# A change to a kernel

A Trainium2 kernel in raw Bass. Each change is traced through the code before it is run; then its result is given, and at the end why.

## The inputs

From the reference program:

~~~python
kernel_name = 'mk_vit_tower_d2_tok_img512_r4_e273f9'
~~~

The reference program's inputs, by name, type and shape:

~~~text
x: float32 [128, 2, 104, 104]
L0_tok_gamma: float32 [10, 104, 104]
L0_tok_beta: float32 [10, 104, 104]
L0_tok_W: float32 [128, 10, 8, 8]
L0_tok_b: float32 [128]
L0_attn_positions: float32 [256, 128]
L0_attn_scales: float32 [256]
L0_attn_values: float32 [256, 128]
L0_attn_W_out: float32 [128, 128]
L0_attn_b_out: float32 [128]
L0_ffn_weight: float32 [128, 128]
L1_ffn_router_w: float32 [64, 128]
L1_ffn_bias: float32 [64]
L1_ffn_shared_w_gate: float32 [2, 64, 128]
L1_ffn_shared_w_up: float32 [2, 64, 128]
L1_ffn_shared_w_down: float32 [2, 128, 64]
L1_ffn_w_gate: float32 [64, 64, 128]
L1_ffn_w_up: float32 [64, 64, 128]
L1_ffn_w_down: float32 [64, 128, 64]
~~~

## The kernel

This version passes the check below. Parts that the changes do not touch are left out, as marked.

~~~python
from contextlib import ExitStack
import concourse.bass as bass
from concourse import mybir
ALU = mybir.AluOpType
ACT = mybir.ActivationFunctionType
AX = mybir.AxisListType
F32 = mybir.dt.float32
BF16 = mybir.dt.bfloat16
I32 = mybir.dt.int32
RMAX = bass.bass_isa.ReduceOp.max
B, CH, S, PATCH, HP = 128, 2, 104, 8, 4
NI = S // PATCH
T = NI * NI
D = 128
# ... lines 15 to 17 left out
TG = 4
GA = -(-T // TG)
NN = 256
# ... lines 21 to 27 left out
NE, F, TOPK = 64, 64, 6
CAP = int(N * TOPK * 2.0 / NE)
CR = -(-CAP // 128) * 128 + 128
ZR = NE * CR
XG = D
XK = D + NE
XB = D + NE + NE // 2
XW = XB + 2
NY = T * TOPK
# ... lines 37 to 39 left out
GSTEPS = ((0, 30), (30, GA))
EARLY = TG * GSTEPS[0][1]
M0 = (TOPK * EARLY - NE + 1) // TG * TG
NT = -(-(TOPK * T + NE - 1) // TG) * TG
Q0, NQ = M0 // TG, NT // TG
QS = -(-(TOPK * EARLY + NE) // TG)
# ... lines 46 to 110 left out
def build(nc, io):
    def dram(name, shape):
        return nc.dram_tensor(name, shape, F32, kind="Internal").ap()
# ... lines 114 to 118 left out
    xed = dram("xed", (ZR + 128, XW))
    out = io["out"].rearrange("b t d -> (b t) d")
    with ExitStack() as ctx:
        def sb(name, shape, dt=F32, c=ctx):
            return c.enter_context(nc.sbuf_tensor(name, shape, dt))
        def sem(name):
            return ctx.enter_context(nc.semaphore(name))
        bank = [ctx.enter_context(nc.psum_tensor(f"bank{i}", [128, 512], F32)) for i in range(4)]
# ... lines 127 to 131 left out
        before = sb("before", [128, 128])
# ... lines 133 to 137 left out
        front(nc, io, sb, bank, wide, dict(
            ident=ident, identb=identb, ones=ones, onesb=onesb, before=before, beforeb=beforeb,
            eps_ln=eps_ln, tenth=tenth, wq=wq, fscale=fscale), h1d, gbd, ytk)
        back(nc, io, sb, sem, bank, wide, dict(
            ident=ident, identb=identb, ones=ones, onesb=onesb, before=before, beforeb=beforeb,
            wq=wq, fscale=fscale, eps_ln=eps_ln), h1d, h3d, h4d, xed, ytk, out)
def front(nc, io, sb0, bank, wide, c, h1d, gbd, ytk):
# ... lines 145 to 148 left out
    with ExitStack() as ctx:
        def sb(name, shape, dt=F32):
            return sb0(name, shape, dt, ctx)
# ... lines 152 to 225 left out
        with nc.Block() as block:
            @block.sync
            def _(sp):
                for i in range(4):
                    w = CH * S * S // 4
                    sp.dma_start(H[:, i * w:(i + 1) * w], io["ximg"][:, i * w:(i + 1) * w]).then_inc(s_img[i], 16)
                for dst, src in ((w5, "w5"), (gam, "gam"), (bet, "bet")):
                    sp.dma_start(dst[:, :, :], io[src]).then_inc(s_w, 16)
                for dst, src in ((tokb, "tokb"), (post, "post"), (valt, "valt"), (wot, "wot"),
                                 (bout, "bout"), (wffn, "wffn")):
                    sp.dma_start(dst[:, :], io[src]).then_inc(s_w, 16)
                sp.dma_start(scb[:, :], io["scales"].partition_broadcast(128)).then_inc(s_w, 16)
# ... lines 238 to 266 left out
            def edges(v, sign, dst, link):
                at = dst
# ... lines 269 to 278 left out
            def weigh(v, link, base, dst):
# ... lines 280 to 283 left out
                link(v.scalar_tensor_tensor(dst, part[:, 31:32], -2.0, part[:, 33:34], ALU.mult, ALU.add))
            @block.vector
            def _(v):
# ... lines 287 to 316 left out
                for k in range(3):
                    src = bank[3][0:1, 0:NN] if k == 0 else psqr[:, :]
                    v.tensor_copy(psq_parts[:, k, :], src).then_inc(s_psp, 1)
                    v.wait_ge(s_psp, k + 1)
                    if k < 2:
                        link(v.tensor_tensor(psqr[:, :], src, psq_parts[:, k, :], ALU.subtract))
# ... lines 323 to 340 left out
            def _(pe):
# ... lines 342 to 344 left out
                for half, (p0, n) in enumerate(((0, 128), (128, T - 128))):
                    for q, src in enumerate((gam, bet)):
                        dst = bank[0][0:n, (2 * half + q) * D:(2 * half + q + 1) * D]
                        for k in range(NCTX):
                            last = pe.matmul(dst, src[:, p0:p0 + n, k], w5[:, k, :], start=(k == 0),
                                             stop=(k == NCTX - 1 and q == 0))
                        if q == 1:
                            last = pe.matmul(dst, ones[0:1, 0:n], tokb[:, :], start=False, stop=True)
                last.then_inc(s_gb, 1)
                for a in range(2):
                    dst = bank[1][:, a * D:(a + 1) * D]
                    pe.matmul(dst, valt[:, a * 128:(a + 1) * 128], wot[:, :], start=True, stop=False)
                    last = pe.matmul(dst, ones[0:1, :], bout[:, :], start=False, stop=True)
# ... lines 358 to 402 left out
        with nc.Block() as block:
            @block.sync
            def _(sp):
                def load(g, slot, rnd):
                    nj = tiles_of(g)
                    after(sp, conv_done, g - 1)
                    sp.dma_start(xs[:, slot, 0:nj, :, :], io["xcol"][:, bass.ds(TG * g, nj), :, :])\
                        .then_inc(xs_in[slot], 16)
                    sp.dma_start(gbx[:, slot, 0:nj * D], gbd[:, bass.ds(TG * D * g, nj * D)])\
                        .then_inc(xs_in[slot], 16)
                def clear(g, slot, rnd):
                    nj = tiles_of(g)
                    sp.dma_start(ytz[:, bass.ds(TG * TOPK * D * g, nj * TOPK * D)].rearrange("p (j n) -> p j n", n=768),
                                 zeros[:, :].unsqueeze(1).to_broadcast([128, nj, 768])).then_inc(yt_zero, 16)
                def store(g, slot, rnd):
                    nj = tiles_of(g)
                    sp.wait_ge(h1_ready, g + 1)
                    sp.dma_start(h1d[:, bass.ds(TG * g, nj), :], tok[:, bass.ds(TG * g, nj), :])\
# ... lines 421 to 427 left out
            def _(p):
                def fold(g, slot, rnd):
                    nj = tiles_of(g)
                    after(p, conv_done, g - 1)
                    for j in range(nj):
                        ins = p.tensor_tensor(
                            weff[:, slot, j, :, :], w5[:, :, :],
                            gam[:, bass.ds(TG * g + j, 1), :].rearrange("p o c -> p (o c)").unsqueeze(2).to_broadcast([128, NCTX, 128]),
                            ALU.mult)
                    ins.then_inc(weff_ready, 1)
                def scale(g, slot, rnd):
# ... lines 439 to 441 left out
                    p.tensor_tensor(lnr[:, 0:nj, :], rr[:, 0:nj, :],
                                    scb[:, :].unsqueeze(1).to_broadcast([128, nj, NN]), ALU.mult).then_inc(rs_ready, 1)
# ... lines 444 to 447 left out
            def _(pe):
                def conv(g, slot, rnd):
# ... lines 450 to 452 left out
                    for j in range(tiles_of(g)):
                        dst = psY[slot][:, j * D:(j + 1) * D]
                        for k in range(NCTX):
                            pe.matmul(dst, xs[:, slot, j, k, :], weff[:, slot, j, k, :], start=(k == 0), stop=False)
                        last = pe.matmul(dst, mstdT[:, :], gbx[:, slot, j * D:(j + 1) * D], start=False, stop=True)
# ... lines 458 to 464 left out
                def cross(g, slot, rnd):
                    pe.wait_ge(xT_ready, g + 1)
                    after(pe, d2_ready, g)
                    for j in range(tiles_of(g)):
                        dst = psD[:, j * NN:(j + 1) * NN]
                        pe.matmul(dst, xT[:, j, :], post[:, :], start=True, stop=False)
                        last = pe.matmul(dst, onesb[0:3, :], psq3[:, :], start=False, stop=True)
# ... lines 472 to 492 left out
            def _(a):
                def copy_h0(g, slot, rnd):
                    a.wait_ge(conv_done, g + 1)
                    nj = tiles_of(g)
                    a.activation(tok[:, bass.ds(TG * g, nj), :], psY[slot][:, 0:nj * D].rearrange("p (j d) -> p j d", d=D),
# ... lines 498 to 539 left out
            def _(v):
                def stats(src, dst6, dst2, nj, done6, done2, g):
                    for j in range(nj):
                        last = v.bn_stats(dst6[:, j, :], src(j))
# ... lines 544 to 549 left out
                def stats0(g, slot, rnd):
                    v.wait_ge(h0_ready, g + 1)
                    stats(lambda j: tok[:, bass.ds(TG * g + j, 1), :].rearrange("p o d -> p (o d)"), bst,
                          lambda j: mv[:, slot, j, :], tiles_of(g), bn0, mv0, g)
                def normalise0(g, slot, rnd):
# ... lines 555 to 559 left out
                    for j in range(nj):
                        last = v.tensor_scalar(xh[:, slot, j, :], tok[:, bass.ds(TG * g + j, 1), :].rearrange("p o d -> p (o d)"),
# ... lines 562 to 596 left out
                def residual(g, slot, rnd):
# ... lines 598 to 602 left out
                    for j in range(nj):
                        t = tok[:, bass.ds(TG * g + j, 1), :].rearrange("p o d -> p (o d)")
                        last = v.scalar_tensor_tensor(t, psO[:, j * D:(j + 1) * D], rz[:, j:j + 1], t, ALU.mult, ALU.add)
                    last.then_inc(h1_ready, 1)
                def stats1(g, slot, rnd):
                    nj = tiles_of(g)
                    v.wait_ge(h1_ready, g + 1)
                    here = tok[:, bass.ds(TG * g, nj), :]
                    v.tensor_reduce(hmax[:, bass.ds(TG * g, nj)], here, AX.X, ALU.max)
                    v.tensor_reduce(hmin[:, bass.ds(TG * g, nj)], here, AX.X, ALU.min)
                    stats(lambda j: tok[:, bass.ds(TG * g + j, 1), :].rearrange("p o d -> p (o d)"), bst1,
                          lambda j: mvs[:, j, :], nj, bn1, mvs_ready, g)
                    v.wait_ge(mvs_ready, g + 1)
                    v.tensor_copy(mv1[:, bass.ds(TG * g, nj), :], mvs[:, 0:nj, :]).then_inc(mv1_ready, 1)
# ... lines 617 to 646 left out
def quantise(v, link, src, scale, tmp, mag, dst):
    link(v.tensor_scalar(tmp, src, scale, FP8_MAX, ALU.mult, ALU.min))
    link(v.tensor_scalar(mag.bitcast(I32), tmp.bitcast(I32), 0x7F800000, None, ALU.bitwise_and))
    link(v.tensor_scalar(mag, mag, MINEXP, ROUND, ALU.max, ALU.mult))
    link(v.scalar_tensor_tensor(tmp, tmp, -FP8_MAX, mag, ALU.max, ALU.add))
    link(v.tensor_tensor(dst, tmp, mag, ALU.subtract))
def rsqrt(v, var, eps, out, xe, half, done, base):
    v.tensor_scalar(xe, var, eps, None, ALU.add).then_inc(done, 1)
    v.wait_ge(done, base + 1)
    v.tensor_scalar(half.bitcast(I32), xe.bitcast(I32), 1, None, ALU.logical_shift_right).then_inc(done, 1)
    v.wait_ge(done, base + 2)
    v.tensor_scalar(out.bitcast(I32), half.bitcast(I32), -1.0, float(0x5F3759DF), ALU.mult, ALU.add).then_inc(done, 1)
    for k in range(3):
        v.wait_ge(done, base + 3 + 3 * k)
        v.tensor_tensor(half, out, out, ALU.mult).then_inc(done, 1)
        v.wait_ge(done, base + 4 + 3 * k)
        v.scalar_tensor_tensor(half, half, -0.5, xe, ALU.mult, ALU.mult).then_inc(done, 1)
        v.wait_ge(done, base + 5 + 3 * k)
        v.scalar_tensor_tensor(out, half, 1.5, out, ALU.add, ALU.mult).then_inc(done, 1)
    v.wait_ge(done, base + RSQRT_STEPS)
RSQRT_STEPS = 12
def back(nc, io, sb0, sem, bank, wide, c, h1d, h3d, h4d, xed, ytk, out):
    ident, identb, ones, onesb = c["ident"], c["identb"], c["ones"], c["onesb"]
    before, beforeb, wq, fscale = c["before"], c["beforeb"], c["wq"], c["fscale"]
    NB = B // 2
    GR = GA
    ES = 4
    C1 = GSTEPS[0][1]
    early = ExitStack()
    def sb(name, shape, dt=F32):
        return sb0(name, shape, dt)
    def sb_early(name, shape, dt=F32):
        return sb0(name, shape, dt, early)
    def entries(engine, table, first, count, top):
        return nc.values_load_multi_w_load_instructions(
            table[0:1, bass.ds(first, count)], engines=[engine], min_val=0, max_val=top,
            skip_runtime_bounds_check_because="the chip computes the table and keeps it within the bounds")[1]
    wgu = sb("wgu", [128, NE, 2 * F])
    wdt = sb("wdt", [F, NE, D])
    rwt = sb("rwt", [128, NE])
    rbias = sb("rbias", [128, NE])
    sgu = sb("sgu", [128, 4 * F])
    sdt = sb("sdt", [128, D])
    zrow = sb("zrow", [128, XW])
    pace = sb("pace", [128, 256])
    h3s = sb("h3s", [128, 4, TG, D])
    xr = sb("xr", [128, 4, TG, XW])
    xrk = xr[:, :, :, :].bitcast(BF16)
# ... lines 695 to 697 left out
    h4 = sb("h4", [128, 2, TG, D])
    eiota = sb("eiota", [NE + 1, 2], I32)
    iiota = sb("iiota", [NE + 1, M0], I32)
    it = sb("it", [NE + 1, M0])
    itin = sb("itin", [NE + 1, M0])
    oh = sb("oh", [NE + 1, M0])
    col = sb("col", [NE + 1, 32])
    coli = sb("coli", [NE, 2], I32)
    diag = sb("diag", [NE, NE])
    tin = sb("tin", [1, NT], I32)
    texp = sb("texp", [1, NT], I32)
# ... lines 709 to 714 stand in the diff
    xe = sb_early("xe", [128, 8])
    sd = sb_early("sd", [128, 8])
    root = sb_early("root", [128, 8])
    ra, rb = root[:, 4:8], root[:, 0:4]
    xq = sb_early("xq", [128, 4, D])
    qmag = sb_early("qmag", [128, 4, D])
    xqb = sb_early("xqb", [128, 4, D], BF16)
    xqT = sb_early("xqT", [128, 4, D], BF16)
    h2 = sb_early("h2", [128, 2, 4, D])
    bstc = sb_early("bstc", [128, 4, 6])
    mvc = sb_early("mvc", [128, 4, 2])
# ... lines 726 to 733 left out
    mvd = sb_early("mvd", [128, TG, 2])
    rc = sb_early("rc", [128, TG])
    xec = sb_early("xec", [128, TG])
    hfc = sb_early("hfc", [128, TG])
    x4T = sb_early("x4T", [128, TG, D])
    lo = sb_early("lo", [128, TG, NE + 2])
    lr = sb_early("lr", [128, TG, NE + 2])
    t8 = sb_early("t8", [128, TG, 8])
    top1 = sb_early("top1", [128, 2, TG])
    slotm = sb_early("slotm", [128, TG, NE])
    valid = sb_early("valid", [128, TG, NE])
# ... lines 745 to 751 stand in the diff
    den = sb_early("den", [128, TG])
    rden = sb_early("rden", [128, TG])
    th = sb_early("th", [128, TG, 2 * F])
    sa = sb_early("sa", [128, TG, 2 * F])
# ... lines 756 to 762 stand in the diff
    hh = sb("hh", [128, 2, TG, F])
    hT = sb("hT", [F, 2, TG, 128])
    yo = sb("yo", [128, ES, TG, D])
    gd = sb("gd", [128, ES, TG])
    idxy = sb("idxy", [128, ES, TG], I32)
# ... lines 768 to 774 stand in the diff
                 "rep_r", "mask_r", "nl_r", "cum_done", "slot_r", "valid_r", "dest0_r", "dest_r", "taken_r",
                 "dk_r", "zk_r", "idx_r", "rank_r", "base_r", "token_r", "ex_r", "em_r", "s6_r", "den_r", "rden_r", "row_r",
                 "th_r", "sa_r", "hs_r", "hst_done", "hsT_r", "sh_done", "h4_r",
                 "first_v", "first_p", "early_v", "early_p", "late_v", "late_p", "tab_ready", "tail_z", "paced",
                 "xet_done", "xeT_r", "geu_done", "the_r", "ae_r", "hh_r", "ht_done", "hT_r", "dn_done", "gd_r", "idxy_r", "yo_r",
                 "add1_r", "add2_r", "add3_r", "ot_r"):
        n[name] = sem(name)
    h1_in = [sem(f"h1_in{i}") for i in range(2)]
    h3_out = [sem(f"h3_out{i}") for i in range(2)]
    h3_in = [sem(f"h3_in{i}") for i in range(4)]
    h4_out = [sem(f"h4_out{i}") for i in range(2)]
    scat = [sem(f"scat{i}") for i in range(4)]
    xin_in = [sem(f"xin_in{i}") for i in range(ES)]
    yo_out = [sem(f"yo_out{i}") for i in range(ES)]
    yg_in = [sem(f"yg_in{i}") for i in range(2)]
    h4_in = [sem(f"h4_in{i}") for i in range(2)]
    ot_out = [sem(f"ot_out{i}") for i in range(2)]
    pQT = bank[0][:, 0:256].bitcast(BF16)
    pF = pX = bank[1]
# ... lines 794 to 803 stand in the diff
    eO = (wide[1][:, 0:512], wide[1][:, 512:1024])
    SP, PE, DVE = mybir.EngineType.SP, mybir.EngineType.PE, mybir.EngineType.DVE
# ... lines 806 to 815 stand in the diff
            p.iota(eiota[:, :], [[0, 2]], base=0, channel_multiplier=1)
            p.iota(tokeni[:, :], [[0, 1]], base=0, channel_multiplier=NY)
            p.iota(iiota[:, :], [[128, M0]], base=0, channel_multiplier=0).then_inc(n["s_c"], 1)
            def scatter(g, slot, rnd):
                nj = tiles_of(g)
                p.wait_ge(n["row_r"], g + 1)
                p.wait_ge(n["rank_r"], g + 1)
                p.wait_ge(n["base_r"], g + 1)
                p.wait_ge(n["idx_r"], g + 1)
                p.nop(nofuse=True)
                for j in range(nj):
                    for k in range(TOPK):
                        p.indirect_dma_start(
                            xed[:, :], bass.IndirectOffsetOnAxis(ap=idxs[:, slot, j, k:k + 1], axis=0),
                            xr[:, slot, j, :], None, bounds_check=ZR - 1, oob_is_err=False).then_inc(scat[slot], 16)
                        after(p, n["paced"], TOPK * TG * g + TOPK * j + k)
                        p.nop(nofuse=True)
                        p.memset(pace[:, :], 0.0).then_inc(n["paced"], 1)
            def spread(q, slot, rnd):
# ... lines 835 to 837 left out
                for j in range(TG):
                    p.indirect_dma_start(
                        ytk[:, :], bass.IndirectOffsetOnAxis(ap=idxy[:, slot, j:j + 1], axis=0),
                        yo[:, slot, j, :], None, bounds_check=128 * NY - 1, oob_is_err=False).then_inc(yo_out[slot], 16)
                    after(p, n["paced"], TOPK * T + TG * q + j)
                    p.nop(nofuse=True)
                    p.memset(pace[:, :], 0.0).then_inc(n["paced"], 1)
            pipeline(p, 0, GR, [(0, scatter)], 4)
            pipeline(p, 0, NQ, [(0, spread)], ES)
        @block.sync
        def _(sp):
            def load_h1(g, slot, rnd):
                after(sp, n["h2_r"], g - 1)
                src = h1d[bass.ds(2 * g, 2), :, :].rearrange("b t d -> t b d")
                sp.dma_start(h1s[:, slot, 0:4:2, :], src[0:HALF[0]]).then_inc(h1_in[slot], 16)
                sp.dma_start(h1s[0:HALF[1], slot, 1:4:2, :], src[HALF[0]:T]).then_inc(h1_in[slot], 16)
            def store_h3(g, slot, rnd):
                sp.wait_ge(n["h3_r"], g + 1)
# ... lines 856 to 868 stand in the diff
                for p in range(2):
                    stored = 3 * rnd + (last - p) // 2 + 1
                    sp.wait_ge(h3_out[p], 32 * (min(stored, NB // 2) if isinstance(stored, int) else stored))
                after(sp, n["h4_r"], g - 3)
                sp.dma_start(h3s[:, slot, 0:nj, :],
                             h3d[bass.ds(TG * 128 * g, nj * 128), :].rearrange("(j p) d -> p j d", p=128))\
                    .then_inc(h3_in[slot], 16)
            def store_h4(g, slot, rnd):
                nj = tiles_of(g)
                sp.wait_ge(n["h4_r"], g + 1)
                sp.dma_start(h4d[bass.ds(TG * 128 * g, nj * 128), :].rearrange("(j p) d -> p j d", p=128),
                             h4[:, slot, 0:nj, :]).then_inc(h4_out[slot], 16)
            braid(sp, 0, place_of(GR + 2, LATE - 1) + 1, LATE - 1,
                  [('b', 0, load_h1), ('b', 3, store_h3), ('r', 3, halves(store_h4)), ('r', 0, load_h3)], 0, GR)
            def load_rows(q, slot, rnd):
                rows = entries(SP, tin, TG * q, TG, ZR)
                after(sp, n["xet_done"], q - ES + 1)
                after(sp, n["idxy_r"], q - ES + 1)
                for j, row in enumerate(rows):
                    sp.dma_start(xin[:, slot, j, :], xed[bass.ds(row, 128), :]).then_inc(xin_in[slot], 16)
            def load_y(g, slot, rnd):
                nj = tiles_of(g)
                after(sp, n["ot_r"], g - 1)
                sp.dma_start(yg[:, slot, 0:nj, :, :],
                             ytk[:, :].rearrange("(p t k) d -> p t k d", p=128, k=TOPK)[:, bass.ds(TG * g, nj), :, :])\
                    .then_inc(yg_in[slot], 16)
                sp.dma_start(h4s[:, slot, 0:nj, :],
                             h4d[bass.ds(TG * 128 * g, nj * 128), :].rearrange("(j p) d -> p j d", p=128))\
                    .then_inc(h4_in[slot], 16)
            def store_out(g, slot, rnd):
                nj = tiles_of(g)
                sp.wait_ge(n["ot_r"], g + 1)
                sp.dma_start(out[bass.ds(TG * 128 * g, nj * 128), :].rearrange("(j p) d -> p j d", p=128),
                             ot[:, slot, 0:nj, :]).then_inc(ot_out[slot], 16)
            def scattered_up_to(groups):
                for k in range(4):
                    sp.wait_ge(scat[k], 16 * TOPK * sum(tiles_of(g) for g in range(k, groups, 4)))
            def spread_up_to(stop):
# ... lines 907 to 913 stand in the diff
                for row in entries(SP, ttail, e, 4, ZR - 128):
# ... lines 915 to 920 stand in the diff
            sp.wait_ge(h4_out[1], 16 * (GR // 2))
            move_sums = [(0, load_y), (2, store_out)]
            weave(sp, SUMS, NQ, NQ, rows, ES, SUMS, move_sums, NS)
            spread_up_to(NQ)
            pipeline(sp, 0, GR, move_sums, begin=NS)
            sp.wait_ge(ot_out[0], 16 * (-(-GR // 2)))
# ... lines 927 to 934 stand in the diff
                for j in range(4):
                    last = pe.transpose(pQT[:, j * D:(j + 1) * D], xqb[:, j, :], identb[:, :])
                last.then_inc(n["qt_done"], 1)
            def ffn(g, slot, rnd):
                pe.wait_ge(n["xqT_r"], g + 1)
                after(pe, n["xnT_r"], g)
                for j in range(4):
                    last = pe.matmul(pF[:, j * D:(j + 1) * D], xqT[:, j, :], wq[:, :], start=True, stop=True)
                last.then_inc(n["ffn_done"], 1)
            def turn_x(g, slot, rnd):
                pe.wait_ge(n["xn_r"], g + 1)
# ... lines 946 to 951 left out
            def scores(g, slot, rnd):
                pe.wait_ge(n["xnT_r"], g + 1)
                after(pe, n["e_r"], 2 * g)
                for i in range(2):
                    for h, m in enumerate(HALF):
                        dst = (pS0, pS1)[h][0:m, 256 * i:256 * i + T]
                        last = pe.matmul(dst, xnT[:, i, 128 * h:128 * h + m], xnT[:, i, 0:T], start=True, stop=True)
# ... lines 959 to 966 left out
                            last = pe.matmul(pP[0:m, 256 * i + D * h:256 * i + D * h + D], e[0:m2, i, 128 * h:128 * h + m],
                                      xn[0:m2, slot, 2 * i + h2_, :], start=(h2_ == 0), stop=(h2_ == 1))
                last.then_inc(n["pv_done"], 1)
            def turn_r(g, slot, rnd):
                pe.wait_ge(n["x4_r"], g + 1)
                after(pe, n["h4_r"], g)
                for j in range(tiles_of(g)):
                    last = pe.transpose(rA[:, j * 128:(j + 1) * 128], xr[:, slot, j, 0:D], ident[:, :])
                last.then_inc(n["x4t_done"], 1)
            def route(g, slot, rnd):
                nj = tiles_of(g)
# ... lines 978 to 983 stand in the diff
                last.then_inc(n["lo_done"], 1)
                after(pe, n["hs_r"], g)
                for j in range(nj):
                    last = pe.matmul(rC[:, j * 128:(j + 1) * 128], x4T[:, j, :], sgu[:, 0:2 * F], start=True, stop=True)
                last.then_inc(n["gate_done"], 1)
            def shared_up(g, slot, rnd):
                pe.wait_ge(n["sa_r"], g + 1)
                for j in range(tiles_of(g)):
                    last = pe.matmul(rC[:, j * 128:(j + 1) * 128], x4T[:, j, :], sgu[:, 2 * F:4 * F],
                                     start=True, stop=True)
                last.then_inc(n["up_done"], 1)
            def count(g, slot, rnd):
# ... lines 996 to 998 left out
                for j in range(nj):
                    dst = rB[:, 256 + j * NE:256 + (j + 1) * NE]
                    for i in range(j + 1):
                        pe.matmul(dst, beforeb[:, :] if i == j else onesb[:, :], mask[:, i, :],
# ... lines 1003 to 1006 left out
            def turn_h(g, slot, rnd):
                pe.wait_ge(n["hs_r"], g + 1)
                for j in range(tiles_of(g)):
                    last = pe.transpose(rA[:, j * 128:(j + 1) * 128], hs[:, j, :], ident[:, :])
                last.then_inc(n["hst_done"], 1)
            def shared_down(g, slot, rnd):
                pe.wait_ge(n["hsT_r"], g + 1)
                for j in range(tiles_of(g)):
                    last = pe.matmul(rA[:, j * D:(j + 1) * D], hsT[:, j, :], sdt[:, :], start=True, stop=True)
                last.then_inc(n["sh_done"], 1)
            def turn_e(q, slot, rnd):
                pe.wait_ge(xin_in[slot], 64 * (rnd + 1))
                after(pe, n["xeT_r"], q - 1)
                for j in range(TG):
                    last = pe.transpose(eT_[slot % 2][:, j * 128:(j + 1) * 128], xin[:, slot, j, 0:D], ident[:, :])
                last.then_inc(n["xet_done"], 1)
            def up(q, slot, rnd):
# ... lines 1024 to 1027 left out
                for j, e in enumerate(experts):
                    last = pe.matmul(eG[slot % 2][:, j * 128:(j + 1) * 128], xeT[:, slot % 2, j, :],
                                     wgu[:, bass.ds(e, 1), :].rearrange("p o f -> p (o f)"), start=True, stop=True)
# ... lines 1031 to 1038 left out
            def down(q, slot, rnd):
# ... lines 1040 to 1043 left out
                for j, e in enumerate(experts):
                    last = pe.matmul(eO[slot % 2][:, j * D:(j + 1) * D], hT[:, slot % 2, j, :],
                                     wdt[:, bass.ds(e, 1), :].rearrange("p o f -> p (o f)"), start=True, stop=True)
# ... lines 1047 to 1050 left out
            def lists_early():
# ... lines 1052 to 1056 left out
                for step, src in ((3, oh), (4, itin)):
                    pe.wait_ge(n["early_v"], step)
                    for i, w in enumerate(range(0, M0, 512)):
                        m = min(512, M0 - w)
                        last = pe.matmul((rA, rC)[i][0:1, 0:m], ones[0:NE + 1, 0:1], src[:, w:w + m],
                                         start=True, stop=True)
                    last.then_inc(n["early_p"], 1)
            def lists_late():
# ... lines 1065 to 1072 left out
                for part in range(3):
                    pe.wait_ge(n["late_v"], 3 + part)
                    pe.matmul(rA[0:1, 0:m], ones[0:NE + 1, 0:1], oh[:, 0:m], start=(part == 0), stop=(part == 2))
                    pe.matmul(rC[0:1, 0:m], ones[0:NE + 1, 0:1], itin[:, 0:m], start=(part == 0), stop=(part == 2))\
                        .then_inc(n["late_p"], 1)
            def stage(a, b, span):
                braid(pe, *span, [('r', 1, halves(count)), ('r', 1, halves(shared_up)), ('b', 1, turn_x),
                                  ('b', 1, scores), ('b', 0, turn_q), ('b', 0, ffn), ('r', 1, halves(turn_h)),
                                  ('r', 1, halves(shared_down)), ('b', 1, mix), ('r', 0, turn_r),
                                  ('r', 0, halves(route))], a, b)
            first_rows()
            stage(*GSTEPS[0], SPAN[0])
            lists_early()
# ... lines 1086 to 1091 stand in the diff
            def copy_q(g, slot, rnd):
                a.wait_ge(n["qt_done"], g + 1)
                after(a, n["ffn_done"], g)
                a.activation(xqT[:, :, :].rearrange("p j d -> p (j d)"), pQT, ACT.Copy)\
                    .then_inc(n["xqT_r"], 1)
            def copy_x(g, slot, rnd):
                a.wait_ge(n["xt_done2"], g + 1)
                after(a, n["s_done"], g)
                a.activation(xnT[:, :, 0:T], pX[:, :].rearrange("p (i t) -> p i t", i=2)[:, :, 0:T], ACT.Copy)\
                    .then_inc(n["xnT_r"], 1)
            def expo(g, slot, rnd):
                a.wait_ge(n["s_done"], g + 1)
                after(a, n["pv_done"], g)
                after(a, n["rzb_r"], g - 1)
                for h, (e, ps, m) in enumerate(((e0, pS0, HALF[0]), (e1, pS1, HALF[1]))):
                    for i in range(2):
                        last = a.activation(e[0:m, i, 0:T], ps[0:m, 256 * i:256 * i + T], ACT.Exp, scale=SCALE,
                                            accum_out=zsum[0:m, slot, 2 * i + h:2 * i + h + 1])
                    last.then_inc(n["e_r"], 1)
            def roots(s_, slot, rnd):
                if not isinstance(s_, int) or s_ < NB:
                    a.wait_ge(n["xea_r"], s_ + 1)
# ... lines 1114 to 1120 stand in the diff
                after(a, n["up_done"], g)
                a.activation(x4T[:, 0:nj, :].rearrange("p j d -> p (j d)"), rA[:, 0:nj * 128], ACT.Copy)\
                    .then_inc(n["x4T_r"], 1)
            def tanh(g, slot, rnd):
                nj = tiles_of(g)
                a.wait_ge(n["gate_done"], g + 1)
                after(a, n["sa_r"], g)
                a.activation(th[:, 0:nj, :], rC[:, 0:nj * 128].rearrange("p (j f) -> p j f", j=nj),
                             ACT.Tanh, scale=0.5).then_inc(n["th_r"], 1)
            def probs(g, slot, rnd):
                a.wait_ge(n["nl_r"], g + 1)
# ... lines 1132 to 1136 left out
            def copy_h(g, slot, rnd):
# ... lines 1138 to 1140 left out
                a.activation(hsT[:, 0:nj, :].rearrange("p j d -> p (j d)"), rA[:, 0:nj * 128], ACT.Copy)\
# ... lines 1142 to 1152 left out
            def copy_y(q, slot, rnd):
                a.wait_ge(n["dn_done"], q + 1)
                a.wait_ge(n["gd_r"], q + 1)
                if not isinstance(q, int) or q >= ES:
                    a.wait_ge(yo_out[slot], 16 * TG * rnd)
                for j in range(TG):
                    last = a.activation(yo[:, slot, j, :], eO[slot % 2][:, j * D:(j + 1) * D], ACT.Copy,
                                        scale=gd[:, slot, j:j + 1])
                last.then_inc(n["yo_r"], 1)
            for span, (s0, s1) in zip(SPAN, GSTEPS):
                braid(a, *span, [('r', 1, halves(tanh)), ('b', 0, roots), ('r', 1, probs), ('b', 1, copy_x), ('b', 1, expo),
                                 ('b', 0, copy_q), ('r', 1, halves(copy_h)), ('r', 0, halves(copy_x4))], s0, s1)
# ... lines 1165 to 1174 stand in the diff
                last.then_inc(n[done6], 1)
                v.wait_ge(n[done6], g + 1)
                v.nop(nofuse=True)
                for j in range(nj):
                    last = v.bn_aggr(dst2[:, j, :], dst6[:, j, :])
                last.then_inc(n[done2], 1)
                v.wait_ge(n[done2], g + 1)
            def stats_q(g, slot, rnd):
                v.wait_ge(h1_in[slot], 32 * (rnd + 1))
                stats(h1s[:, slot, :, :], bstb, mvb, 4, "bnb", "mvb_r", g)
                v.tensor_scalar(xe[:, 4:8], mvb[:, :, 1], 0.0, None, ALU.add).then_inc(n["xea_r"], 1)
# ... lines 1186 to 1189 left out
            def quant(g, slot, rnd):
                after(v, n["xqb_r"], g)
                for j in range(4):
                    last = v.tensor_scalar(xq[:, j, :], h1s[:, slot, j, :], mvb[:, j, 0:1], ra[:, j:j + 1],
# ... lines 1194 to 1198 left out
                v.tensor_scalar(qmag[:, :, :].bitcast(I32), xq[:, :, :].bitcast(I32), 0x7F800000, None,
# ... lines 1200 to 1208 left out
            def ffn_out(g, slot, rnd):
# ... lines 1210 to 1212 left out
                v.scalar_tensor_tensor(h2[:, slot, :, :], pF[:, :].rearrange("p (j d) -> p j d", j=4),
                                       fscale[:, 1:2], h1s[:, slot, :, :], ALU.mult, ALU.add).then_inc(n["h2_r"], 1)
                v.wait_ge(n["h2_r"], g + 1)
                stats(h2[:, slot, :, :], bstc, mvc, 4, "bnc", "mvc_r", g)
                v.tensor_scalar(xe[:, 0:4], mvc[:, :, 1], 0.0, None, ALU.add).then_inc(n["xeb_r"], 1)
# ... lines 1218 to 1237 left out
            def norm(g, slot, rnd):
# ... lines 1239 to 1241 left out
                stats(h3s[:, slot, :, :], bstd, mvd, nj, "bnd", "mvd_r", g)
                rsqrt(v, mvd[:, 0:nj, 1], LN_EPS, rc[:, 0:nj], xec[:, 0:nj], hfc[:, 0:nj], n["rsc"], RSQRT_STEPS * g)
                scattered(g, slot, rnd)
                for j in range(nj):
                    last = v.tensor_scalar(xr[:, slot, j, 0:D], h3s[:, slot, j, :], mvd[:, j, 0:1], rc[:, j:j + 1],
                                           ALU.subtract, ALU.mult)
                last.then_inc(n["x4_r"], 1)
            def scattered(g, slot, rnd):
                if not isinstance(g, int) or g >= 4:
                    v.wait_ge(scat[slot], 16 * TOPK * TG * rnd)
            def choose(g, slot, rnd):
# ... lines 1253 to 1255 left out
                v.tensor_tensor(lo[:, 0:nj, 0:NE], rB[:, 0:nj * NE].rearrange("p (j e) -> p j e", j=nj),
                                rbias[:, :].unsqueeze(1).to_broadcast([128, nj, NE]), ALU.add).then_inc(n["lo_r"], 1)
# ... lines 1258 to 1264 left out
                for j in range(nj):
                    last = v.match_replace(lr[:, j, :], t8[:, j, :], lo[:, j, :], -BIG)
                last.then_inc(n["rep_r"], 1)
                v.wait_ge(n["rep_r"], g + 1)
                v.tensor_scalar(mask[:, 0:nj, :], lr[:, 0:nj, 0:NE], -BIG / 2, None, ALU.is_le).then_inc(n["mask_r"], 1)
# ... lines 1270 to 1282 left out
            def place(g, slot, rnd):
# ... lines 1284 to 1286 left out
                v.tensor_tensor(slotm[:, 0:nj, :], rB[:, 256:256 + nj * NE].rearrange("p (j e) -> p j e", j=nj),
                                taken[:, :].unsqueeze(1).to_broadcast([128, nj, NE]), ALU.add).then_inc(n["slot_r"], 1)
# ... lines 1289 to 1292 left out
                v.tensor_tensor(dest[:, 0:nj, :], slotm[:, 0:nj, :],
                                first1[:, :].unsqueeze(1).to_broadcast([128, nj, NE]), ALU.add).then_inc(n["dest0_r"], 1)
# ... lines 1295 to 1303 left out
                v.tensor_scalar(zk[:, 0:nj, :], dk[:, 0:nj, 0:TOPK], 0.0, float(ZR + 1), ALU.is_equal, ALU.mult)\
                    .then_inc(n["zk_r"], 1)
                v.wait_ge(n["zk_r"], g + 1)
                v.scalar_tensor_tensor(idxs[:, slot, 0:nj, :], dk[:, 0:nj, 0:TOPK], -1.0, zk[:, 0:nj, :],
                                       ALU.add, ALU.add).then_inc(n["idx_r"], 1)
            def denominator(g, slot, rnd):
                nj = tiles_of(g)
                v.wait_ge(n["ex_r"], g + 1)
                v.tensor_tensor(lr[:, 0:nj, 0:NE], ex[:, 0:nj, :], mask[:, 0:nj, :], ALU.mult).then_inc(n["em_r"], 1)
                v.wait_ge(n["em_r"], g + 1)
                v.tensor_reduce(s6[:, 0:nj], lr[:, 0:nj, 0:NE], AX.X, ALU.add).then_inc(n["s6_r"], 1)
                v.wait_ge(n["s6_r"], g + 1)
                v.scalar_tensor_tensor(den[:, 0:nj], zz[:, 0:nj], 1e-9, s6[:, 0:nj], ALU.mult, ALU.add)\
                    .then_inc(n["den_r"], 1)
                v.wait_ge(n["den_r"], g + 1)
                v.reciprocal(rden[:, 0:nj], den[:, 0:nj]).then_inc(n["rden_r"], 1)
                for j in range(nj):
                    last = v.tensor_tensor_scan(xrk[:, slot, j, 2 * XK:2 * XB], onesb[:, 0:NE], mask[:, j, :],
                                                float(TOPK * j - 1), ALU.mult, ALU.add)
                last.then_inc(n["rank_r"], 1)
                v.tensor_scalar(xr[:, slot, 0:nj, XB:XW], token[:, 0:1].unsqueeze(1).to_broadcast([128, nj, 2]), 0.0, None,
                                ALU.add).then_inc(n["base_r"], 1)
# ... lines 1326 to 1341 stand in the diff
                    count[0] += 1
                    ins.then_inc(n[name], 1)
                    v.wait_ge(n[name], count[0])
                return link
            link = link_to("s_c2")
            C = NE
            link(v.tensor_copy(col[:, 12:13], eiota[:, 0:1]))
            link(v.tensor_scalar(col[0:C, 5:6], col[0:C, 12:13], float(CR), None, ALU.mult))
            link(v.memset(col[C:C + 1, 12:13], 0.0))
            link(v.memset(col[C:C + 1, 2:3], 128.0 * 16384))
            link(v.memset(col[C:C + 1, 18:19], 128.0 * 16384))
            link(v.memset(col[C:C + 1, 8:9], float(ZR)))
            link(v.memset(col[C:C + 1, 4:5], float(ZR)))
            link(v.tensor_copy(token[:, :], tokeni[:, :]))
            link(v.tensor_scalar(col[0:C, 10:11], col[0:C, 5:6], 1.0, None, ALU.add))
# ... lines 1357 to 1363 stand in the diff
                if pad:
                    link(v.memset(it[C:C + 1, 0:width], 0.0))
                link(v.scalar_tensor_tensor(itin[:, 0:width], it[:, 0:width], base, oh[:, 0:width], ALU.add, ALU.mult))
                return v.tensor_scalar(oh[:, 0:width], oh[:, 0:width], col[:, 12:13], None, ALU.mult)
            def counted(groups, ready, done):
                v.wait_ge(n["taken_r"], groups)
                v.wait_ge(n["h4_r"], groups)
                v.nop(nofuse=True).then_inc(n[ready], 1)
                v.wait_ge(n[done], 1)
                link(v.tensor_scalar(col[0:C, 7:8], rB[0:C, 0:1], float(CAP), None, ALU.min))
            def tables_early():
                link(v.tensor_copy(it[:, :], iiota[:, :]))
                counted(C1, "early_v", "early_p")
# ... lines 1377 to 1386 left out
                for step, dst in ((3, texp), (4, tin)):
                    v.wait_ge(n["early_p"], step)
                    for i, w in enumerate(range(0, M0, 512)):
                        m = min(512, M0 - w)
                        link(v.tensor_copy(dst[:, w:w + m], (rA, rC)[i][0:1, 0:m]))
                    v.nop(nofuse=True).then_inc(n["early_v"], 1)
                v.nop(nofuse=True).then_inc(n["tab_ready"], 1)
            def tables_late():
# ... lines 1395 to 1397 left out
                counted(GR, "late_v", "late_p")
# ... lines 1399 to 1427 left out
                link(v.tensor_copy(texp[:, M0:NT], rA[0:1, 0:m]))
                link(v.tensor_copy(tin[:, M0:NT], rC[0:1, 0:m]))
                link(v.tensor_copy(ttail[:, :], rB[0:1, 192:192 + NE]))
                v.nop(nofuse=True).then_inc(n["tab_ready"], 1)
            def pick(q, slot, rnd):
                experts = entries(DVE, texp, TG * q, TG, NE - 1)
                v.wait_ge(xin_in[slot], 64 * (rnd + 1))
                after(v, n["yo_r"], q - ES + 1)
                v.nop(nofuse=True)
                for j, e in enumerate(experts):
                    last = v.tensor_copy(gd[:, slot, j:j + 1], xin[:, slot, j, bass.ds(e + XG, 1)])
                last.then_inc(n["gd_r"], 1)
# ... lines 1440 to 1446 stand in the diff
                half = slot % 2
                gu = eG[half][:, :].rearrange("p (j f) -> p j f", j=TG)
                v.wait_ge(n["the_r"], q + 1)
                after(v, n["hh_r"], q)
                v.scalar_tensor_tensor(ae[:, :, :], the[:, half, :, :], 1.0, gu[:, :, 0:F], ALU.add, ALU.mult)\
                    .then_inc(n["ae_r"], 1)
                v.wait_ge(n["ae_r"], q + 1)
                after(v, n["ht_done"], q - 1)
                v.tensor_tensor(hh[:, half, :, :], ae[:, :, :], gu[:, :, F:2 * F], ALU.mult).then_inc(n["hh_r"], 1)
            def copy_hT(q, slot, rnd):
                v.wait_ge(n["ht_done"], q + 1)
# ... lines 1458 to 1481 left out
            pipeline(v, 0, NQ, hidden, ES, end=SUMS - 1)
            weave(v, SUMS - 1, NQ + 2, NQ, hidden, ES, SUMS - 1, [(0, add_up)], NS)
            pipeline(v, 0, GR, [(0, add_up)], begin=NS)
def lay_out(a):
# ... lines 1486 to 1499 left out
    return {
# ... lines 1501 to 1512 left out
        "rwt": np.asarray(a["L1_ffn_router_w"]).T,
        "rbias": np.asarray(a["L1_ffn_bias"]).reshape(1, NE),
        "sgu": np.concatenate([sg.reshape(2 * F, D), su.reshape(2 * F, D)]).T,
        "sdt": sd.transpose(0, 2, 1).reshape(2 * F, D),
        "wgu": np.concatenate([wg, wu], axis=1).transpose(2, 0, 1),
        "wdt": np.asarray(a["L1_ffn_w_down"]).transpose(2, 0, 1),
    }
def kernel(**inputs):
# ... lines 1521 to 1524 left out
    arrays, io = {}, {}
    for name, a in lay_out(inputs).items():
        arrays[f"in_{name}"] = _np.ascontiguousarray(a)
        io[name] = nc.dram_tensor(f"in_{name}", arrays[f"in_{name}"].shape, F32, kind="ExternalInput").ap()
    io["out"] = nc.dram_tensor("out_tokens", (B, T, D), F32, kind="ExternalOutput").ap()
    build(nc, io)
    r = _run(nc, [arrays], core_ids=[0])
    return r.results[0]["out_tokens"]
~~~

## The check

Each version is built for the chip and then run in the instruction-level simulator with its race detector on. The run must end, and the outputs must be finite and agree with the reference within bounds. A version can fail by a data race, a semaphore race, a deadlock, NaN or inf, wrong values, a read of memory that it has not written, or a refusal by the build. The simulator fills memory that was never written with NaN and refuses most reads of bytes that still belong to an earlier tile. The race detector takes semaphore waits and drains, with what follows from them, as order. Queue order serves between TensorE's matmuls and transposes, except in the row-tile case below; on another engine it does not order a compute instruction's write after an earlier compute instruction's read, whatever the distance. It also counts as data races, when nothing orders them, two engines on one PSUM bank and 32-partition quadrant, reads included; two matmuls from different row tiles of one tiling mode into one bank and quadrant; and two Pool instructions in which different Q7 cores both read or both write the same 16 partitions, the cores being counted from each operand's start partition. A wait on an engine's compute instruction covers its earlier compute instructions. Most reads of SBUF or PSUM bytes last written under another tensor's name are refused, padding included.

## Change 1, to the kernel above

~~~diff
--- before.py
+++ after.py
@@ -709,6 +709,7 @@
     ttail = sb("ttail", [1, NE], I32)
     token = sb("token", [128, 1])
     tokeni = sb("tokeni", [128, 1], I32)
+    idxs = sb("idxs", [128, 4, TG, TOPK], I32)
     h1s = sb_early("h1s", [128, 2, 4, D])
     bstb = sb_early("bstb", [128, 4, 6])
     mvb = sb_early("mvb", [128, 4, 2])
@@ -745,7 +746,6 @@
     dest = sb_early("dest", [128, TG, NE])
     dk = sb_early("dk", [128, TG, 8])
     zk = sb_early("zk", [128, TG, TOPK])
-    idxs = sb_early("idxs", [128, 4, TG, TOPK], I32)
     ex = sb_early("ex", [128, TG, NE])
     zz = sb_early("zz4", [128, TG])
     s6 = sb_early("s6", [128, TG])
@@ -756,7 +756,8 @@
     hs = sb_early("hs", [128, TG, 2 * F])
     hsT = sb_early("hsT", [128, TG, D])
     early.close()
-    xin = xr
+    xin = sb("xin", [128, ES, TG, XW])
+    xink = xin[:, :, :, :].bitcast(BF16)
     xeT = sb("xeT", [128, 2, TG, 128])
     the = sb("the", [128, 2, TG, F])
     ae = sb("ae", [128, TG, F])
@@ -768,7 +769,7 @@
     yg = sb("yg", [128, 2, TG, TOPK, D])
     h4s, ot = h3s, h4
     n = {}
-    for name in ("s_wt", "s_c", "s_c2", "s_z", "s_half",
+    for name in ("s_wt", "s_ws", "s_zr", "s_c", "s_c2", "s_h1", "s_xe",
                  "bnb", "mvb_r", "xea_r", "xq_r", "q_r", "xqb_r", "qt_done", "xqT_r", "ffn_done", "h2_r", "bnc",
                  "mvc_r", "xeb_r", "sd_r", "root_r", "xn_r", "xt_done2", "xnT_r", "s_done", "e_r", "pv_done", "rzb_r", "h3_r",
                  "bnd", "mvd_r", "rsc", "x4_r", "x4t_done", "x4T_r", "lo_done", "gate_done", "up_done", "lo_r", "top_r",
@@ -794,10 +795,9 @@
     pS0, pS1 = bank[2], bank[3]
     pP, rA = wide[0][:, 0:512], wide[0][:, 512:1024]
     rB, rC = wide[1][:, 0:512], wide[1][:, 512:1024]
-    LATE = 7
+    LATE = 6
     CUT = place_of(GSTEPS[0][1], LATE) + 1
     SPAN = [(0, CUT, LATE), (CUT, place_of(GA, LATE + 1) + 1, LATE + 1)]
-    WEIGHTS = 16 * 7
     eT_ = (bank[0], bank[2])
     eG = (bank[1], bank[3])
     eH = (wide[0][:, 0:512], wide[0][:, 512:1024])
@@ -806,10 +806,10 @@
     with nc.Block() as block:
         @block.gpsimd
         def _(p):
+            p.memset(h1s[:, :, :, :], 0.0).then_inc(n["s_h1"], 1)
+            p.memset(xe[:, :], 1.0).then_inc(n["s_xe"], 1)
             p.memset(zrow[:, 0:XB], 0.0)
             p.memset(zrow[:, XB:XW], OUTSIDE).then_inc(n["s_c"], 1)
-            p.memset(xe[:, :], 1.0).then_inc(n["s_half"], 1)
-            p.memset(h1s[:, :, :, :], 0.0).then_inc(n["s_c"], 1)
             p.memset(lo[:, :, :], BIG)
             p.memset(taken[:, :], 0.0)
             p.memset(col[:, :], 0.0)
@@ -856,13 +856,7 @@
                 dst = h3d[bass.ds(2 * T * g, 2 * T), :].rearrange("(b t) d -> t b d", t=T)
                 sp.dma_start(dst[0:HALF[0]], h3[:, slot, 0:4:2, :]).then_inc(h3_out[slot], 16)
                 sp.dma_start(dst[HALF[0]:T], h3[0:HALF[1], slot, 1:4:2, :]).then_inc(h3_out[slot], 16)
-            sp.wait_ge(n["s_c"], 3)
-            sp.dma_start(wgu[:, :, :], io["wgu"]).then_inc(n["s_wt"], 16)
-            sp.dma_start(wdt[:, :, :], io["wdt"]).then_inc(n["s_wt"], 16)
-            sp.dma_start(rbias[:, :], io["rbias"].rearrange("o e -> (o e)").partition_broadcast(128)).then_inc(n["s_wt"], 16)
-            for dst, src in ((rwt, "rwt"), (sgu, "sgu"), (sdt, "sdt")):
-                sp.dma_start(dst[:, :], io[src]).then_inc(n["s_wt"], 16)
-            sp.dma_start(xed[ZR:ZR + 128, :], zrow[:, :]).then_inc(n["s_wt"], 16)
+            sp.wait_ge(n["s_h1"], 1)
             def load_h3(g, slot, rnd):
                 nj = tiles_of(g)
                 last = 3 * (slot // 2) + 2 + slot % 2
@@ -907,7 +901,8 @@
                 for k in range(ES):
                     sp.wait_ge(yo_out[k], 16 * TG * len(range(k, stop, ES)))
             sp.wait_ge(n["tab_ready"], 2)
-            scattered_up_to(GR)
+            sp.wait_ge(n["s_zr"], 16)
+            scattered_up_to(C1)
             rows = [(0, load_rows)]
             pipeline(sp, 0, NQ, rows, ES, end=2 * ES)
             for e in range(0, NE, 4):
@@ -915,6 +910,7 @@
                     sp.dma_start(xed[bass.ds(row, 128), :], zrow[:, :]).then_inc(n["tail_z"], 16)
             pipeline(sp, 0, NQ, rows, ES, begin=2 * ES, end=Q0)
             sp.wait_ge(n["tail_z"], 16 * NE)
+            scattered_up_to(GR)
             pipeline(sp, 0, NQ, rows, ES, begin=Q0, end=SUMS)
             spread_up_to(QS)
             sp.wait_ge(h4_out[0], 16 * (-(-GR // 2)))
@@ -927,8 +923,6 @@
             sp.wait_ge(ot_out[1], 16 * (GR // 2))
         @block.tensor
         def _(pe):
-            pe.wait_ge(n["s_wt"], WEIGHTS)
-            pe.wait_ge(n["s_c"], 3)
             def turn_q(g, slot, rnd):
                 pe.wait_ge(n["xqb_r"], g + 1)
                 after(pe, n["xqT_r"], g)
@@ -978,6 +972,7 @@
                 pe.wait_ge(n["x4T_r"], g + 1)
                 after(pe, n["taken_r"], g)
                 after(pe, n["slot_r"], g)
+                pe.wait_ge(n["s_ws"], 64)
                 for j in range(nj):
                     dst = rB[:, j * NE:(j + 1) * NE]
                     last = pe.matmul(dst, x4T[:, j, :], rwt[:, :], start=True, stop=True)
@@ -1086,6 +1081,7 @@
             stage(*GSTEPS[1], SPAN[1])
             lists_late()
             pe.wait_ge(n["tab_ready"], 2)
+            pe.wait_ge(n["s_wt"], 32)
             pipeline(pe, 0, NQ, [(0, turn_e), (1, up), (3, down), (2, turn_hh)], ES)
         @block.scalar
         def _(a):
@@ -1114,7 +1110,17 @@
                 after(a, n["xeb_r"], s_)
                 after(a, n["root_r"], s_)
                 a.activation(sd[:, :], xe[:, :], ACT.Sqrt, bias=c["eps_ln"][:, :]).then_inc(n["sd_r"], 1)
-            a.wait_ge(n["s_half"], 3)
+            a.wait_ge(h1_in[0], 32)
+            a.wait_ge(h1_in[1], 32)
+            a.dma_start(rwt[:, :], io["rwt"]).then_inc(n["s_ws"], 16)
+            a.dma_start(sgu[:, :], io["sgu"]).then_inc(n["s_ws"], 16)
+            a.dma_start(sdt[:, :], io["sdt"]).then_inc(n["s_ws"], 16)
+            a.dma_start(rbias[:, :], io["rbias"].rearrange("o e -> (o e)").partition_broadcast(128)).then_inc(n["s_ws"], 16)
+            a.dma_start(wgu[:, :, :], io["wgu"]).then_inc(n["s_wt"], 16)
+            a.dma_start(wdt[:, :, :], io["wdt"]).then_inc(n["s_wt"], 16)
+            a.wait_ge(n["s_c"], 1)
+            a.dma_start(xed[ZR:ZR + 128, :], zrow[:, :]).then_inc(n["s_zr"], 16)
+            a.wait_ge(n["s_xe"], 1)
             def copy_x4(g, slot, rnd):
                 nj = tiles_of(g)
                 a.wait_ge(n["x4t_done"], g + 1)
@@ -1165,10 +1171,7 @@
             pipeline(a, 0, NQ, [(0, copy_xe), (1, tanh_e), (3, copy_y)], ES)
         @block.vector
         def _(v):
-            v.wait_ge(n["s_wt"], WEIGHTS)
-            v.tensor_scalar(wdt[:, :, :], wdt[:, :, :], 0.5, None, ALU.mult).then_inc(n["s_half"], 1)
-            v.tensor_scalar(sdt[:, :], sdt[:, :], 0.25, None, ALU.mult).then_inc(n["s_half"], 1)
-            v.wait_ge(n["s_c"], 3)
+            v.wait_ge(n["s_c"], 2)
             def stats(src, dst6, dst2, nj, done6, done2, g):
                 for j in range(nj):
                     last = v.bn_stats(dst6[:, j, :], src[:, j, :])
@@ -1326,16 +1329,17 @@
                 v.wait_ge(n["base_r"], g + 1)
                 v.tensor_scalar(token[:, :], token[:, :], float(TG * TOPK), None, ALU.add).then_inc(n["token_r"], 1)
                 v.wait_ge(n["rden_r"], g + 1)
-                v.tensor_tensor(xr[:, slot, 0:nj, XG:XK], lr[:, 0:nj, 0:NE],
-                                rden[:, 0:nj].unsqueeze(2).to_broadcast([128, nj, NE]), ALU.mult).then_inc(n["row_r"], 1)
+                v.scalar_tensor_tensor(xr[:, slot, 0:nj, XG:XK], lr[:, 0:nj, 0:NE], 0.5,
+                                       rden[:, 0:nj].unsqueeze(2).to_broadcast([128, nj, NE]), ALU.mult, ALU.mult)\
+                    .then_inc(n["row_r"], 1)
             def shared_out(g, slot, rnd):
                 nj = tiles_of(g)
                 half, pairs = slot % 2, 2 * rnd + slot // 2
                 v.wait_ge(n["sh_done"], g + 1)
                 if not isinstance(g, int) or g >= 2:
                     v.wait_ge(h4_out[half], 16 * pairs)
-                v.tensor_tensor(h4[:, half, 0:nj, :], rA[:, 0:nj * D].rearrange("p (j d) -> p j d", j=nj),
-                                h3s[:, slot, 0:nj, :], ALU.add).then_inc(n["h4_r"], 1)
+                v.scalar_tensor_tensor(h4[:, half, 0:nj, :], rA[:, 0:nj * D].rearrange("p (j d) -> p j d", j=nj), 0.25,
+                                       h3s[:, slot, 0:nj, :], ALU.mult, ALU.add).then_inc(n["h4_r"], 1)
             def link_to(name):
                 count = [0]
                 def link(ins):
@@ -1357,7 +1361,7 @@
             v.tensor_scalar(diag[:, :], ident[0:C, 0:C], col[0:C, 10:11], None, ALU.mult).then_inc(n["first_v"], 1)
             v.wait_ge(n["first_p"], 1)
             link(v.tensor_copy(first1[:, :], rB[:, 0:NE]))
-            v.wait_ge(n["s_half"], 3)
+            v.wait_ge(n["s_xe"], 1)
             def rows_of(width, start, end, base, pad):
                 link(v.tensor_scalar(itin[:, 0:width], it[:, 0:width], start, None, ALU.is_ge))
                 link(v.scalar_tensor_tensor(oh[:, 0:width], it[:, 0:width], end, itin[:, 0:width], ALU.is_lt, ALU.mult))
@@ -1440,7 +1444,7 @@
                 if not isinstance(q, int) or q >= ES:
                     v.wait_ge(yo_out[slot], 16 * TG * rnd)
                 for j, e in enumerate(experts):
-                    last = v.tensor_tensor(idxy[:, slot, j:j + 1], xrk[:, slot, j, bass.ds(e + 2 * XK, 1)],
+                    last = v.tensor_tensor(idxy[:, slot, j:j + 1], xink[:, slot, j, bass.ds(e + 2 * XK, 1)],
                                            xin[:, slot, j, XB:XB + 1], ALU.add)
                 last.then_inc(n["idxy_r"], 1)
             def act_e(q, slot, rnd):
~~~

### Trace

1. Hunks in order.
 - `idxs` (4·4·6·4 = 384 B per partition) moves from `sb_early` to `sb`.
 - `xin = xr` becomes its own `[128, ES, TG, XW]` tensor after `early.close()`, with a view `xink`.
 - Semaphores: `s_z`, `s_half` go; `s_ws`, `s_zr`, `s_h1`, `s_xe` come.
 - `LATE` 7 to 6; `WEIGHTS` goes.
 - Pool memsets of `h1s` and `xe` come first, with their own semaphores.
 - SP loses the weight loads and its `s_c` wait; it waits on `s_h1`.
 - SP tail: `s_zr`, then `scattered_up_to(C1)`; `scattered_up_to(GR)` moves to before `begin=Q0`.
 - PE loses two opening waits; `route` waits `s_ws` 64, and the expert pipeline waits `s_wt` 32.
 - ACT issues the weight DMAs and the `xed[ZR:]` store.
 - DVE no longer scales `wdt` and `sdt`; it waits `s_c` 2.
 - Factors 0.5 and 0.25 enter the gate write and `shared_out`. One wait is renamed; `pick` reads `xink`.

2. Space. XW = 128+64+32+2 = 226, so `xin` is 16·226·4 = 14464 B. The printed tensors after `early.close()` are xeT 4096, the 2048, ae 1024, hh 2048, hT 4096, yo 8192, gd 64, idxy 64, yg 24576: 46208, now 60672. The persistent printed ones are led by wgu and wdt (65536), xr 14464, four 656-wide lists (10496), tin and texp (8640), h3s 8192, h4 4096, about 117 KiB or less with the rest. The total is near 180 KiB against the roughly 208 KiB that the Trainium skill's SBUF page gives. There is ample room.

3. `s_c` counts. The increments are now the `zrow[:, XB:XW]` memset (1) and `iiota` (2); the hunk runs straight into the printed iotas, so nothing hides between. DVE's `wait_ge(n["s_c"], 2)` covers earlier Pool instructions: `h1s`, `xe`, `lo`, `taken`, `col`, `eiota`, `tokeni`. ACT's wait of 1 covers both halves of `zrow`. No printed line still waits for 3.

4. `h1s`: could the load land before the memset? SP has `sp.wait_ge(n["s_h1"], 1)` before the braid. DVE reads the padding partitions after `s_c` 2. Ordered. `xe`: DVE's first write follows `s_c` 2, and ACT's first Sqrt follows `s_xe` 1.

5. Deadlock at ACT's opening? ACT waits `h1_in[0]` and `h1_in[1]` at 32. `load_h1(0)` and `load_h1(1)` have `after(sp, h2_r, -1)` and `after(sp, h2_r, 0)`, with nothing to wait for, and two DMAs of 16 each per slot. Both are issued with ACT idle. Could g=2 increments meet the wait on slot 0? `load_h1(2)` needs `h2_r` 1, which needs ACT's `xqT`, after ACT's wait. Only the first 32 can meet it.

6. Weights. `s_ws` gets four 16s, all waited at 64 in `route` before `rwt`. `sgu` and `sdt` are read by PE later in its queue. `rbias` is read by DVE beside `rB`; the lines of `choose` before that read are left out, but the read shares an instruction with the `rB` scores that PE writes after `s_ws`. `wgu` and `wdt` give 32, waited before `up` and `down`. These are plain HWDGE loads, legal from ACT. Nothing scales the weights now, so no second writer remains.

7. Arithmetic. Formerly 0.5·wdt; now the gate in `xr[:, XG:XK]` is `(lr·0.5)·rden`, copied to `gd`, which is `copy_y`'s scale. The product is the same. Formerly 0.25·sdt; now `(rA·0.25)+h3s`. That has one PSUM input and one SBUF input, with an fp32 SBUF output, which the PSUM page allows. The gate hunk has SBUF inputs only, all starting at partition 0.

8. Old `xin = xr` made loads wait for every scatter. Now late scatters may still be reading SBUF when `load_rows(0)` overwrites the early region. They read `xr` (persistent) and `idxs` (now persistent). Both survive. Are other early readers finished? SP first waits `tab_ready` 2. DVE posts that after `counted(GR, ...)`, which waits `h4_r` 43; ACT's `hsT`, `th`, `ex` writes and PE's `x4T`, `hs` reads feed that chain. The h3 stores were waited for by `load_h3`'s `h3_out` counts on SP itself. Closed by `sp.wait_ge(n["tab_ready"], 2)`.

9. `scattered_up_to(C1)`, C1 = 30: can later scatters fill the count for earlier ones? The DMA page warns of this for a shared semaphore. Slot 2 has early groups 2, 6, ..., 26; the next is 30. Before writing `xr` for group 30, DVE runs `scattered`: `scat[2] >= 16·6·4·7`, exactly the early total (7 groups). Pool issues group 30 only after its `row_r`. So the early total can be met only by early increments. Slot 0: 0..28 is 8 groups, next 32 with rnd 8. It holds there too.

10. Do early loads overlap late scatters in `xed`? M0 = (720−64+1)//4·4 = 656, Q0 = 164. Early assignments fill 720 blocks of 128; flooring per expert loses less than 64, so at least 657 full tiles exist when nothing is dropped, and a shorter list would be padded with row ZR. Tiles below M0 hold only rows of groups below 30; late groups append beyond them. Rows up to ZR+127 come from `s_zr`, waited at 16. From q=164 on, `scattered_up_to(GR)` stands first.

11. Tail clears now run beside late scatters. They write 128 rows from each expert's final count, while scatters write below that count. The final rows stay within CR, which has at least 128 spare. Late tiles wait `tail_z` 1024 and all scatters, so each partial tile is complete. These are disjoint rows in DRAM; the 24 scatters of one group already rely on disjoint rows of `xed`, and the expert loads beside the tail clears likewise. `zrow` reaches SP through `s_c`, ACT's DMA and `s_zr`.

12. `xink[..., e + 2*XK]` is the same bf16 column that `xrk[..., 2*XK:2*XB]` wrote, carried by full-row DMAs. `xin` has every column written by `load_rows` under its own name, waited by `xin_in[slot] >= 64*(rnd+1)`.

13. `LATE` 6: SP's braid now uses 5. `load_h3(g)` needs b-trips up to `last` = 2, 3, 5, 6 for g = 0..3, i.e. 2+⌊3g/2⌋. `store_h3` has lag 3, so trip b is issued at step b+3 = 5, 6, 8, 9. `braid` and `place_of` are left out; with three b-steps per two r-groups, `load_h3` stands at steps 5, 7, 8, 10, and it follows `store_h3` in the list. For groups 0 and 2 the margin is zero, yet the order holds. Rows: g=40 needs b = 20991//338 = 62, and `last` is 62; g=41 needs 63 and has 63. PE, ACT and DVE keep their distance of one to SP (6 against 5). No cycle shows.

14. Forecast: no fault was found. The riskiest new access is expert loads beside late scatters in `xed`, closed by the full-tile bound M0 and by `scattered_up_to(GR)` before `begin=Q0`. The next is the tight `LATE`, which rests partly on unprinted helpers. A pass is expected.

Verdict before the run: it passes the check (chance of passing: 82 in 100).

### Result

The version passed the check. It also gave the right result on a Trainium2 chip.

## Why change 1 passed

A near version deadlocked:

~~~text
DeadlockException: Deadlock detected!
simulate(): machine quiescent with 9 timeline(s) still parked — deadlock:
  Core 0: SP waits for an instruction of its own.
  The program has branches, so an instruction said to be still to come may never run.
  Core 0: SP is stuck at I-4396 (EventSemaphore, just before kernel.py:867): h3_out0 (Sem196) is 32 and must be >= 64. SP I-4402 (DMACopy, kernel.py:857) would add 16, but comes 4 instructions after this wait, on the same engine; 25 more instructions would add to it.
[cut]
~~~

From that version to this one:

~~~diff
--- before.py
+++ after.py
@@ -796,5 +796,5 @@
     pP, rA = wide[0][:, 0:512], wide[0][:, 512:1024]
     rB, rC = wide[1][:, 0:512], wide[1][:, 512:1024]
-    LATE = 5
+    LATE = 6
     CUT = place_of(GSTEPS[0][1], LATE) + 1
     SPAN = [(0, CUT, LATE), (CUT, place_of(GA, LATE + 1) + 1, LATE + 1)]
~~~

The tightest place is SP's braid, run with `LATE - 1`. There `load_h3` reloads rows that `store_h3` wrote, on the same queue, so SP must issue each store before it waits for it. For group 0, `last` is 2, so `stored` is 2 for p=0 and `sp.wait_ge(h3_out[p], ...)` asks 64. That needs the stores of pairs 0 and 2. `store_h3` lags by 3, so pair 2 is stored at step 5.

With `LATE = 6` SP gets 5, and `load_h3`, listed after `store_h3`, likely first stands at step 5, behind that store. With `LATE = 5` SP gets 4. The message then shows SP stuck with `h3_out0` at 32 and 64 asked. Of the missing 32, the message names 16 from a `store_h3` DMA four instructions later on SP itself; the second DMA of that store adds the other 16. The values fit group 0 or group 1 in the first round; group 0 is likely, since it comes first.

The rule comes from the code and the message: an engine cannot pass a wait whose only remaining increments stand later in its own queue. The body of `braid` is not printed, but the two runs bracket the limit. The earlier value 7 left one step more.

The other new overlap, expert loads beside late scatters, is held by M0 and by `scattered_up_to(GR)` before `begin=Q0`.

The trace in hindsight. The forecast was right. Step 13 decided it: the margin in SP's braid is zero, and the near version, one step tighter, deadlocks at that very wait. One statement there is false: "PE, ACT and DVE keep their distance of one to SP (6 against 5)". PE and ACT take `SPAN`, whose second entry carries `LATE + 1`, so past `CUT` they run at 7 against SP's 5. DVE's braid is not printed. The placing of loads at steps 5, 7, 8, 10 rested on the left-out `braid` and `place_of`; the two runs support the first of them. Step 2's total rested partly on left-out allocations, and step 6 on left-out lines of `choose`; the pass settles both doubts. The chip's right result stands beside the simulator's.

To carry over. When a change alters the lag in a braid where one queue both stores data and waits for that store before reloading it, work out for the first groups whether the store is issued before the wait.
